# A change to a kernel

A Trainium2 kernel in raw Bass. Each change is traced through the code before it is run; then its result is given, and at the end why.

## The inputs

From the reference program:

~~~python
kernel_name = 'mk_xattn_seq_d2_seqx_r8_d05f78'
~~~

The reference program's inputs, by name, type and shape:

~~~text
x: float32 [16, 256, 160]
ctx_2048: float32 [16, 64, 256]
fside_S_0: float32 [256]
L0_xattn_W_q: float32 [160, 160]
L0_xattn_W_k: float32 [256, 160]
L0_xattn_W_v: float32 [256, 160]
L0_xattn_W_k_ip: float32 [256, 160]
L0_xattn_W_v_ip: float32 [256, 160]
L0_xattn_W_out: float32 [160, 160]
L0_xattn_b_out: float32 [160]
L1_xattn_Wq: float32 [160, 160]
L1_xattn_Wk: float32 [160, 256]
L1_xattn_Wv: float32 [160, 256]
L1_xattn_Wk_ip: float32 [160, 256]
L1_xattn_Wv_ip: float32 [160, 256]
L1_xattn_Wo: float32 [160, 160]
L1_xattn_bo: float32 [160]
~~~

## The kernel

This version passes the check below. Parts that the changes do not touch are left out, as marked.

~~~python
from contextlib import ExitStack
import numpy as np
import concourse.bass as bass
from concourse import mybir
F32 = mybir.dt.float32
BF16 = mybir.dt.bfloat16
ALU = mybir.AluOpType
ACT = mybir.ActivationFunctionType
AX_X = mybir.AxisListType.X
B, S, C, E, T = 16, 256, 160, 256, 64
H, D = 20, 8
N_IP = 4
PAIRS, R = H // 2, 2 * D
HC = C // 2
HP = PAIRS // 2
ROWS = B * S
NT = (T - N_IP, T)
# ... lines 18 to 23 left out
KR = 16 * len(Q_PARTS)
KM = KR + 4
V_COLS, NUM0, SUM0, QUAD0, VW_COLS = 16, 16, 24, 26, 32
KE = 2
IP_ROW = 32
Z1 = IP_ROW + H * N_IP
STEPS_UNROLLED = 4
N_G = 2 * B
C_ID, C_KHH, C_MV0, C_MV1, C_MHH0, C_MHH1, C_QSEL, C_MVH, C_ONE, C_END = np.cumsum(
    [0, 128, 2, 16, 16, 2, 2, VW_COLS, 2 * H, 128]).tolist()
def constants():
# ... lines 35 to 38 left out
    for layer, (mv, mhh) in enumerate(((C_MV0, C_MHH0), (C_MV1, C_MHH1))):
# ... lines 40 to 45 left out
    for half in range(2):
        for ch in range(HC):
            c[ch, C_MVH + half * H + (half * HC + ch) // D] = 1
    c[:, C_ONE:C_ONE + 128] = 1
    rows = np.zeros((2, 4, 128), np.float32)
    for layer in range(2):
        for part in range(2):
            for hh in range(2):
                rows[layer, 2 * part + hh, hh * NT[layer]:(hh + 1) * NT[layer]] = 1
    bf16 = mybir.dt.np(BF16)
    return c, rows.astype(bf16), np.eye(128).astype(bf16)
class At:
    def __init__(self, base, i=None):
        self.base, self.i = base, i
    def n(self, mul=1, add=0):
        v = self.base * mul + add
        return v if self.i is None else self.i * (STEPS_UNROLLED * mul) + v
    def block(self, mul=1, add=0):
        v = self.base // 2 * mul + add
        return v if self.i is None else self.i * (STEPS_UNROLLED // 2 * mul) + v
    def plus(self, k):
        return At(self.base + k, self.i)
    @property
    def layer(self):
        return self.base // B
def need(eng, sem, n):
    if not isinstance(n, int) or n > 0:
        eng.wait_ge(sem, n)
# ... lines 74 to 124 stand in the diff
            else:
                continue
            f = (w, t + d, k)
            order.append((t, f))
            plan[f] = bank, last.get(bank)
            last[bank] = f
    return order, plan
def xattn_kernel(nc, xT, ctxT, ctx0, ctx1, side, WQ, WK, WKIP, WV, WVIP, WO0, WREM, WOP, WO1, BO,
                 consts, ones_rows, ident16, outT):
    order, plan = bank_users()
    with ExitStack() as stack:
        def sb(name, shape, dt=F32):
            return stack.enter_context(nc.sbuf_tensor(name, shape, dt))
        def sem(name):
            return stack.enter_context(nc.semaphore(name))
        cst = sb("cst", [128, C_END])
        id16 = sb("id16", [128, 128], BF16)
        wq = [sb(f"wq{n}", [HC, 2, C]) for n in range(2)]
        wk = [sb(f"wk{n}", [128, KE, C]) for n in range(2)]
        wkip, wvip = sb("wkip", [128, KE, C]), sb("wvip", [128, KE, C])
        wv1 = sb("wv1", [128, KE, C])
        wo0 = sb("wo0", [128, C])
        wrem = sb("wrem", [Z1, C])
        wop = sb("wop", [HC, 2, C])
        wo1 = sb("wo1", [HC, 2, C])
# ... lines 150 to 153 left out
        kt = [sb(f"kt{n}", [HC, 2, B, T]) for n in range(2)]
# ... lines 155 to 158 left out
        qp = sb("qp", [HC, 3, 2, 2 * S], BF16)
        qr = sb("qr", [HC, 2 * S])
        kmk = sb("kmk", [HC, 2, 2, 128])
        kp = sb("kp", [HC, 3, 2, 2, 128], BF16)
        krem = sb("krem", [HC, 2, 2, 128])
# ... lines 164 to 167 left out
        mt = sb("mt", [4 * PAIRS, 2, S], BF16)
# ... lines 169 to 174 left out
        cw = sb("cw", [128, 2, KE, M2[0] + T + C])
        cw1 = sb("cw1", [128, 2, KE, M2[1]])
        vpb = sb("vpb", [HC, 2, 2, Z1])
        wz = sb("wz", [Z1, 2, C])
# ... lines 179 to 182 left out
        zt = sb("zt", [128, 2, S])
        e40 = sb("e40", [128, 8, 2 * H])
        e160 = sb("e160", [128, 3, 2 * H, N_IP])
        ps = stack.enter_context(nc.psum_tensor("ps", [128, 8, 512], F32))
        w_in, rest_in = sem("w_in"), sem("rest_in")
# ... lines 188 to 191 left out
        setup_ps, setup_sb, inv_step, simw_made = sem("setup_ps"), sem("setup_sb"), sem("inv_step"), sem("simw_made")
        q_ps, q_h, q_r, q_m, q_l = (sem(f"q_{n}") for n in ("ps", "h", "r", "m", "l"))
        k_mask, k_h, k_r, k_m, k_l = (sem(f"k_{n}") for n in ("mask", "h", "r", "m", "l"))
# ... lines 195 to 197 left out
        sc_ps, red_done, m_hi, m_lo, mt_ps, mt_sb = (
            sem(n) for n in ("sc_ps", "red_done", "m_hi", "m_lo", "mt_ps", "mt_sb"))
        st_ps, exp_done, u_ps, w_done, core_done = (sem(n) for n in ("st_ps", "exp_done", "u_ps", "w_done", "core_done"))
        vk_ps, v_made, sim_made, gram_made, simv_made = (
            sem(n) for n in ("vk_ps", "v_made", "sim_made", "gram_made", "simv_made"))
        vpb_made, vw_ps, wz_made = sem("vpb_made"), sem("vw_ps"), sem("wz_made")
        ot_sb, ot_ps, r_made, stat_made, z_made = (sem(n) for n in ("ot_sb", "ot_ps", "r_made", "stat_made", "z_made"))
# ... lines 205 to 207 left out
        pool_chain, act_chain = sem("pool_chain"), sem("act_chain")
        zt_ps, zt_sb, y_ps, y_sb, out_done = (sem(n) for n in ("zt_ps", "zt_sb", "y_ps", "y_sb", "out_done"))
        ident = cst[:, C_ID:C_ID + 128]
        def stats(lo, hi):
            return stat[:, :, :, lo:hi].rearrange("p t a c -> p (t a) c")
        def by_head(ap):
            return ap.rearrange("p (a h) -> p a h", h=2)
        def consumed(f, a):
            what, k = f[0], f[2]
            if what == "u":
                return w_done, a.n(5, k + 1)
            if what == "q":
                return q_r, a.n(1, 1)
            if what == "ot":
                return z_made, a.n(2, k + 1)
            if what == "sc":
                return red_done, a.n(6, 6 if k == 4 else k + 1)
            if what == "vk":
                return (gram_made if a.layer == 0 else v_made), a.n(1, 1)
            return {"mt": mt_sb, "zt": zt_sb, "vw": wz_made, "y": y_sb}[what], a.n(1, 1)
        def bank_of(what, a, k):
            return plan[what, a.base, k][0]
        def claim_bank(pe, what, a, k):
            if a.i is None:
                bank, before = plan[what, a.base, k]
                if before:
                    pe.wait_ge(*consumed(before, At(before[1])))
                return bank
            bank, before = plan[what, a.base + STEPS_UNROLLED, k]
            pe.wait_ge(*consumed(before, At(before[1] - STEPS_UNROLLED, a.i)))
            assert bank == plan[what, a.base, k][0]
            return bank
        def run(steps, stages, before_loop=None):
            def body(t):
                for what, d, k in stages_of(steps, t.base):
                    stages[what](t.plus(d), k)
            def program(eng):
                t = FIRST_STEP
                while t <= LAST_STEP:
                    if t in LOOPS:
                        if before_loop:
                            before_loop(t)
                        with eng.Fori(0, LOOPS[t]) as i:
                            for u in range(STEPS_UNROLLED):
                                body(At(t + u, i))
                        t += STEPS_UNROLLED * LOOPS[t]
                    else:
# ... lines 255 to 260 stand in the diff
            sp.dma_start(x[:, :, 0:2 * S], xT[:, :, 0:2 * S]).then_inc(x_in[0], 16)
            sp.dma_start(wq[0][:, :, :], WQ[0]).then_inc(w_in, 16)
            sp.dma_start(cst[:, :], consts).then_inc(w_in, 16)
            sp.dma_start(wvip[:, :, :], WVIP).then_inc(kv_in[1], 16)
            for n in range(2):
                for slot in range(2):
                    for b2 in range(2):
                        sp.dma_start(ks[n][KR:KM, slot, :, b2, :],
                                     ones_rows[n].unsqueeze(1).broadcast_to([4, PAIRS, 128])).then_inc(rows_in, 16)
            for n in range(2):
                sp.dma_start(cw[:, n, :, M2[0] + T:], WV[0]).then_inc(rest_in, 16)
            sp.dma_start(id16[:, :], ident16).then_inc(rest_in, 16)
            sp.dma_start(x[:, :, 2 * S:4 * S], xT[:, :, 2 * S:4 * S]).then_inc(x_in[1], 16)
            sp.dma_start(wk[1][:, :, :], WK[1]).then_inc(rest_in, 16)
            sp.dma_start(wop[:, :, :], WOP).then_inc(rest_in, 16)
            sp.dma_start(wrem[:, :], WREM).then_inc(rest_in, 16)
# ... lines 277 to 281 left out
            sp.dma_start(wv1[:, :, :], WV[1]).then_inc(rest_in, 16)
            sp.dma_start(x[:, :, 4 * S:], xT[:, :, 4 * S:]).then_inc(x_in[2], 16)
            def load_context(a, _):
                n = a.base % 2
                dst, src, first = ((cw[:, n, :, 0:M2[0] + T], ctx0, 0) if a.layer == 0
                                   else (cw1[:, n, :, :], ctx1, B))
                batch = fixed(sp, a.n(1, -first))
                need(sp, vk_ps, a.n(1, -1))
                sp.dma_start(dst, src[bass.ds(batch, 1)].rearrange("o p k t -> (o p) k t")).then_inc(cw_in[n], 16)
            def store(a, _):
                c = fixed(sp, a.n(S, -ROWS))
                sp.wait_ge(y_sb, a.n(1, 1))
                sp.dma_start(outT[:, :, bass.ds(c, S)], x[:, :, bass.ds(c, S)]).then_inc(out_done, 16)
            def stack_keys(a, _):
                sp.wait_ge(k_l, a.block(1, 1))
                slot = a.base // 2 % 2
                for j, part in enumerate(K_PARTS):
                    sp.dma_start(ks[a.layer][16 * j:16 * j + 16, slot, :, :, :], kp[:, part]).then_inc(k_stacked, 16)
            def stack_queries(a, _):
                sp.wait_ge(q_l, a.n(1, 1))
                slot = a.base // 2 % 2
                for j, part in enumerate(Q_PARTS):
                    sp.dma_start(qs[16 * j:16 * j + 16, slot, :, :], qp[:, part]).then_inc(q_stacked, 16)
            def stack_maxima(a, _):
                sp.wait_ge(mt_sb, a.n(1, 1))
                slot, b2 = a.base // 2 % 2, a.base % 2
                sp.dma_start(qs[KR:KM, slot, :, b2 * S:(b2 + 1) * S], mt[:, b2, :]).then_inc(m_stacked[b2], 16)
            run(SP_STEP, {"cwd": load_context, "outd": store, "kd": stack_keys, "qd": stack_queries,
                          "mtd": stack_maxima})(sp)
            sp.wait_ge(out_done, 16 * B)
        @block.tensor
        def _(pe):
            def accumulate(out, pairs_, sem_=None, **kw):
                for n, (l, r) in enumerate(pairs_):
                    last = nc.tensor.matmul(out, l, r, start=(n == 0), stop=(n == len(pairs_) - 1), **kw)
                if sem_ is not None:
                    last.then_inc(sem_, 1)
# ... lines 319 to 333 left out
            def setup(a, _):
# ... lines 335 to 337 left out
                pe.wait_ge(w_in, 32)
# ... lines 339 to 341 left out
            def keys1(a, _):
                pe.wait_ge(setup_sb, 8)
# ... lines 344 to 346 left out
            def q(a, _):
                half, lay = a.base % 2, a.layer
                if lay == 0:
                    if a.base == 0:
                        pe.wait_ge(w_in, 32)
                        pe.wait_ge(x_in[0], 16)
                    elif a.base == 2:
                        pe.wait_ge(x_in[1], 16)
                    elif a.base == 4:
                        pe.wait_ge(x_in[2], 16)
                else:
                    pe.wait_ge(y_sb, a.block(2, 2 - B))
                bank = claim_bank(pe, "q", a, 0)
                rows = bass.ds(a.block(2 * S, -lay * ROWS), 2 * S)
                accumulate(ps[0:HC, bank, :], [(wq[lay][:, h, half * HC:(half + 1) * HC], x[:, h, rows])
                                               for h in range(2)], q_ps)
            def sc(a, f):
                slot, b2 = a.base // 2 % 2, a.base % 2
                if f == 0:
                    pe.wait_ge(q_stacked, a.block(16 * len(Q_PARTS), 16 * len(Q_PARTS)))
                    pe.wait_ge(k_stacked, a.block(16 * len(K_PARTS), 16 * len(K_PARTS)))
                bank = claim_bank(pe, "sc", a, f)
                units = [(f // 2, 4 * (f % 2) + n) for n in range(4)] if f < 4 else [(n // 2, 8 + n % 2) for n in range(4)]
                for n, (tile, pair) in enumerate(units):
                    c = b2 * S + tile * 128
                    last = nc.tensor.matmul(ps[:, bank, n * 128:(n + 1) * 128], qs[0:KR, slot, pair, c:c + 128],
                                            ks[a.layer][0:KR, slot, pair, b2, :], start=True, stop=True)
                last.then_inc(sc_ps, 1)
            def mt_(a, _):
                pe.wait_ge(m_lo, a.n(1, 1))
                if a.base == 0:
# ... lines 378 to 384 stand in the diff
                slot, b2, m = a.base // 2 % 2, a.base % 2, M2[a.layer]
                if c == 0:
                    pe.wait_ge(m_stacked[b2], a.block(16, 16))
                    if a.base in (0, B):
                        pe.wait_ge(rows_in, 16 * 8)
                if a.base == 0 and c == 0:
                    pe.wait_ge(setup_sb, 12)
                need(pe, exp_done, a.n(5, c - 1))
                for n in range(2):
                    pair = 2 * c + n
                    last = nc.tensor.matmul(ps[0:m, 2 + (a.base + c) % 2, n * S:(n + 1) * S],
                                            ks[a.layer][0:KM, slot, pair, b2, 0:m],
                                            qs[0:KM, slot, pair, b2 * S:(b2 + 1) * S], start=True, stop=True)
                last.then_inc(st_ps, 1)
            def u(a, c):
# ... lines 400 to 402 left out
                need(pe, w_done, a.n(5, c - 1))
                nc.tensor.matmul(ps[0:M2[0], 4 + (a.base + c) % 2, :], gram[:, a.base % 2, :],
                                 pt[0:M2[0], a.base % 2, 2 * c:2 * c + 2, :].rearrange("p a b -> p (a b)"),
                                 start=True, stop=True).then_inc(u_ps, 1)
            def out_of(pair):
                j, grp = pair % 4, pair // 4
                return ps[32 * j:32 * j + VW_COLS, 6 + grp // 2, (grp % 2) * S:(grp % 2 + 1) * S]
            def group(grp):
                return range(4 * grp, min(4 * grp + 4, PAIRS))
            def pv(a, grp):
                if grp == 0:
                    need(pe, ot_sb, a.n(1, 0))
                    if a.base == 0:
                        pe.wait_ge(setup_sb, 12)
                    pe.wait_ge(v_made if a.layer else simv_made, a.n(1, 1))
                    if a.base in (0, B):
                        pe.wait_ge(vsum, 4)
                pe.wait_ge(exp_done, a.n(5, (2, 4, 5)[grp]))
                m = M2[a.layer]
                for pair in group(grp):
                    last = nc.tensor.matmul(out_of(pair), vb[a.layer][:, a.base % 2, pair, :],
                                            pt[0:m, a.base % 2, pair, :], start=(grp != 1),
                                            stop=(a.layer == 1), skip_group_check=True)
                if grp == 2 and a.layer == 1:
                    last.then_inc(core_done, 1)
            def quad(a, grp):
                pe.wait_ge(w_done, a.n(5, (2, 4, 5)[grp]))
                for pair in group(grp):
                    last = nc.tensor.matmul(out_of(pair), cst[0:M2[0], C_QSEL:C_QSEL + VW_COLS],
                                            wt[:, a.base % 2, pair, :], start=False, stop=True, skip_group_check=True)
                if grp == 2:
                    last.then_inc(core_done, 1)
            def vk(a, _):
                n = a.base % 2
                pe.wait_ge(cw_in[n], a.block(16, 16))
                if a.base in (0, B):
                    pe.wait_ge(rest_in, 16 * 12)
# ... lines 440 to 453 stand in the diff
                for grp in range(3):
                    p = 32 * len(group(grp))
                    last = nc.tensor.transpose(ps[:, bank, grp * 128:grp * 128 + p],
                                               ots[0:p, grp, tile * 128:(tile + 1) * 128], cst[0:p, C_ID:C_ID + p])
                last.then_inc(ot_ps, 1)
            def zt_(a, _):
                if a.layer == 0:
                    pe.wait_ge(ip_z, a.n(1, 1))
                pe.wait_ge(z_made, a.n(2, 2))
                bank = claim_bank(pe, "zt", a, 0)
                for tile in range(2):
                    for h, (lo, hi) in enumerate(((0, 128), (128, C + H * N_IP)) if a.layer == 0 else ((0, HC), (HC, C))):
                        last = nc.tensor.transpose(ps[0:hi - lo, bank, h * S + tile * 128:h * S + (tile + 1) * 128],
                                                   z[:, a.base % 2, tile, lo:hi], ident)
                last.then_inc(zt_ps, 1)
            def y(a, _):
                pe.wait_ge(zt_sb, a.n(1, 1))
                if a.layer == 0:
                    pe.wait_ge(wz_made, a.n(1, 1))
                bank = claim_bank(pe, "y", a, 0)
                for mh in range(2):
                    cols = slice(mh * HC, (mh + 1) * HC)
                    if a.layer == 0:
                        ops = [(wo0[:, cols], zt[:, 0, :]), (wz[:, a.base % 2, cols], zt[0:Z1, 1, :])]
                    else:
                        ops = [(wo1[:, h, cols], zt[0:HC, h, :]) for h in range(2)]
# ... lines 480 to 486 stand in the diff
        @block.scalar
        def _(act):
            nc.scalar.preload_act_table_set("natural_log_exp_and_others")
            for n in range(2):
                cols = slice(n * 8 * T, (n + 1) * 8 * T)
                act.dma_start(ca[:, :, cols], ctxT[:, :, cols]).then_inc(c_in[n], 16)
# ... lines 493 to 495 left out
            def keep_keys(layer, n, first):
                for half in range(2):
                    act.wait_ge(setup_ps, first + half)
                    nc.scalar.copy(kt[layer][:, half, 8 * n:8 * n + 8, 0:NT[layer]],
                                   ps[0:HC, 2 + 2 * half + n, :].rearrange("p (b t) -> p b t", t=T)[:, :, 0:NT[layer]]
                                   ).then_inc(setup_sb, 1)
            keep_keys(0, 0, 1)
            act.wait_ge(setup_ps, 4)
            for half in range(2):
                nc.scalar.copy(kt[0][:, half, :, T - N_IP:],
                               ps[0:HC, 6, half * 64:(half + 1) * 64].rearrange("p (b t) -> p b t", t=N_IP)).then_inc(setup_sb, 1)
            def setup(a, _):
                keep_keys(0, 1, 5)
                act.wait_ge(setup_ps, 9)
                nc.scalar.copy(vipt[:, :, :, :].rearrange("p h b t -> p (h b t)"), ps[0:HC, 7, 0:128]).then_inc(setup_sb, 1)
                nc.scalar.copy(inv[:, 0, :], ps[:, 7, 128:192]).then_inc(setup_sb, 1)
            def iplen(a, _):
# ... lines 513 to 516 left out
            def keys1(a, _):
                for n in range(2):
                    keep_keys(1, n, 10 + 2 * n)
            def otev(a, _):
# ... lines 521 to 523 left out
                nc.scalar.copy(ots[0:64, 2, :], ps[0:64, 7, 0:S]).then_inc(ot_sb, 1)
            def qh(a, _):
                half = a.base % 2
                act.wait_ge(q_ps, a.n(1, 1))
                need(act, q_stacked, a.block(16 * len(Q_PARTS), 0))
                nc.scalar.copy(qp[:, 0, half, :], ps[0:HC, bank_of("q", a, 0), :]).then_inc(q_h, 1)
            def qm(a, _):
                act.wait_ge(q_r, a.n(1, 1))
                nc.scalar.copy(qp[:, 1, a.base % 2, :], qr[:, :]).then_inc(q_m, 1)
            def kh(a, _):
                act.wait_ge(k_mask, a.block(1, 1))
                need(act, k_stacked, a.block(16 * len(K_PARTS), 0))
                nc.scalar.copy(kp[:, 0, :, :, :].rearrange("p a b c -> p (a b c)"), kmk[:, :, :, :].rearrange("p a b c -> p (a b c)")).then_inc(k_h, 1)
            def km(a, _):
                act.wait_ge(k_r, a.block(1, 1))
                nc.scalar.copy(kp[:, 1, :, :, :].rearrange("p a b c -> p (a b c)"), krem[:, :, :, :].rearrange("p a b c -> p (a b c)")).then_inc(k_m, 1)
            def exp(a, c):
                m = M2[a.layer]
                act.wait_ge(st_ps, a.n(5, c + 1))
                if c == 0:
                    need(act, core_done, a.n(1, -1))
                nc.scalar.activation(pt[0:m, a.base % 2, 2 * c:2 * c + 2, :].rearrange("p a b -> p (a b)"),
                                     ps[0:m, 2 + (a.base + c) % 2, :], ACT.Exp, scale=SCALE).then_inc(exp_done, 1)
            def rsq(a, _):
                act.wait_ge(ip_q2, a.n(1, 1))
                nc.scalar.activation(e40[:, 2, :], e40[:, 1, :], ACT.Ln).then_inc(act_chain, 1)
                act.wait_ge(act_chain, a.n(1, 2))
                nc.scalar.activation(e40[:, 3, :], e40[:, 2, :], ACT.Exp, scale=-0.5).then_inc(ip_rsq, 1)
            def ipe(a, _):
                act.wait_ge(ip_less, a.n(1, 1))
                nc.scalar.activation(e160[:, 2, :, :], e160[:, 1, :, :], ACT.Exp).then_inc(ip_exp, 1)
# ... lines 555 to 561 stand in the diff
                bank = bank_of("zt", a, 0)
                if a.layer == 0:
                    nc.scalar.copy(zt[:, 0, :], ps[:, bank, 0:S])
                    nc.scalar.copy(zt[0:Z1, 1, :], ps[0:Z1, bank, S:2 * S]).then_inc(zt_sb, 1)
                else:
                    nc.scalar.copy(zt[0:HC, :, :], ps[0:HC, bank, :].rearrange("p (a b) -> p a b", a=2)).then_inc(zt_sb, 1)
            run(ACT_STEP, {"otev": otev, "qh": qh, "qm": qm, "kh": kh, "km": km, "exp": exp, "rsq": rsq, "ipe": ipe,
                           "mtev": mtev, "ztev": ztev, "setup": setup, "iplen": iplen, "keys1": keys1})(act)
        @block.vector
        def _(dve):
            for n in range(2):
                nc.vector.memset(vb[n][:, :, :, :], 0.0).then_inc(zeroed, 1)
            nc.vector.memset(vpb[:, :, :, 0:IP_ROW], 0.0).then_inc(zeroed, 1)
            dve.wait_ge(c_in[0], 32)
            dve.wait_ge(c_in[1], 16)
            ipc = ca[:, :, :].rearrange("p k (b t) -> p k b t", t=T)[:, :, :, T - N_IP:]
            for e in range(KE):
                last = nc.vector.tensor_tensor(ipsq[:, e, :].rearrange("p (b t) -> p b t", t=N_IP), ipc[:, e], ipc[:, e], ALU.mult)
            last.then_inc(sq_made, 1)
            dve.wait_ge(w_in, 32)
            dve.wait_ge(zeroed, 3)
            for n, col in ((0, C_MHH0), (1, C_MHH1)):
                for ring in range(2):
                    nc.vector.tensor_copy(vb[n][:, ring, :, SUM0:SUM0 + 2],
                                          cst[0:M2[n], col:col + 2].unsqueeze(1).broadcast_to([M2[n], PAIRS, 2])).then_inc(vsum, 1)
            def qr_(a, _):
                half = a.base % 2
                dve.wait_ge(q_h, a.n(1, 1))
                need(dve, q_l, a.n(1, 0))
                nc.vector.tensor_tensor(qr[:, :], ps[0:HC, bank_of("q", a, 0), :], qp[:, 0, half, :],
                                        ALU.subtract).then_inc(q_r, 1)
            def w(a, c):
# ... lines 594 to 597 left out
                nc.vector.tensor_tensor(wt[:, r, 2 * c:2 * c + 2, :].rearrange("p a b -> p (a b)"),
                                        ps[0:M2[0], 4 + (a.base + c) % 2, :],
                                        pt[0:M2[0], r, 2 * c:2 * c + 2, :].rearrange("p a b -> p (a b)"),
                                        ALU.mult).then_inc(w_done, 1)
            def on(a, tile):
                dve.wait_ge(ot_ps, a.n(2, tile + 1))
                o = ps[:, bank_of("ot", a, tile), 0:PAIRS * VW_COLS].rearrange("p (a c) -> p a c", c=VW_COLS)
# ... lines 605 to 612 left out
                nc.vector.tensor_tensor(z[:, a.base % 2, tile, 0:C].rearrange("p (a b c) -> p a b c", b=2, c=D),
                                        o[:, :, 0:R].rearrange("p a (b c) -> p a b c", c=D),
                                        rs[:, tile, :, :].unsqueeze(3).broadcast_to([128, PAIRS, 2, D]),
                                        ALU.mult).then_inc(z_made, 1)
            def red(a, f):
                nt = NT[a.layer]
# ... lines 619 to 629 left out
            def neg(a, _):
# ... lines 631 to 633 left out
                nc.vector.tensor_scalar(mc[:, :, 0, :, :], src, -1.0, None, ALU.mult).then_inc(m_hi, 1)
                dve.wait_ge(m_hi, a.n(1, 1))
                for tile in range(2):
                    last = nc.vector.scalar_tensor_tensor(mc[:, tile, 1, :, :], src[:, tile], -1.0, mc[:, tile, 0, :, :],
                                                          ALU.mult, ALU.subtract)
                last.then_inc(m_lo, 1)
            def ipa(a, _):
                dve.wait_ge(stat_made, a.n(2, 2))
                need(dve, ip_fused, a.n(1, 0))
                nc.vector.scalar_tensor_tensor(by_head(e40[:, 0, :]), stats(8, 10), EPS2, stats(8, 10),
                                               ALU.mult, ALU.mult).then_inc(ip_least, 1)
# ... lines 645 to 648 left out
                nc.vector.tensor_scalar(e40[:, 0, :], e40[:, 1, :], -0.5, None, ALU.mult).then_inc(ip_half, 1)
            def ipm(a, _):
                dve.wait_ge(ip_fused, a.n(1, 1))
                nc.vector.tensor_reduce(e40[:, 7, :], e160[:, 0, :, :], AX_X, ALU.max).then_inc(ip_max, 1)
            def ipr(a, _):
                dve.wait_ge(ip_exp, a.n(1, 1))
                nc.vector.tensor_reduce(e40[:, 5, :], e160[:, 2, :, :], AX_X, ALU.add).then_inc(ip_sum, 1)
                dve.wait_ge(ip_sum, a.n(1, 1))
                nc.vector.reciprocal(e40[:, 6, :], e40[:, 5, :]).then_inc(ip_rec, 1)
            def vprep(a, _):
# ... lines 659 to 665 stand in the diff
                                        ALU.mult).then_inc(v_made, 1)
                if lay:
                    return
                if a.base == 0:
                    dve.wait_ge(simw_made, 1)
                need(dve, simv_made, a.n(1, 0))
                nc.vector.tensor_tensor(sim8[:, :, :], o[:, NT[0]:T].unsqueeze(1).broadcast_to([m, 2, N_IP]),
                                        simw[:, bass.ds(a.n(), 1), :, :].rearrange("p o h n -> p (o h) n"),
                                        ALU.mult).then_inc(sim_made, 1)
                nc.vector.tensor_tensor(gram[:, r, :].rearrange("p (h t) -> p h t", h=2),
                                        o[:, 0:NT[0]].unsqueeze(1).broadcast_to([m, 2, NT[0]]),
                                        cst[0:m, C_MHH0:C_MHH0 + 2].unsqueeze(2).broadcast_to([m, 2, NT[0]]),
                                        ALU.mult).then_inc(gram_made, 1)
                dve.wait_ge(sim_made, a.n(1, 1))
                nc.vector.tensor_copy(vb[0][:, r, :, NUM0:NUM0 + 8],
                                      sim8[:, :, :].rearrange("p a b -> p (a b)").unsqueeze(1).broadcast_to([m, PAIRS, 8])
                                      ).then_inc(simv_made, 1)
# ... lines 683 to 689 stand in the diff
                bank = bank_of("y", a, 0)
                rows = bass.ds(a.n(S, -a.layer * ROWS), S)
                for mh in range(2):
# ... lines 693 to 699 stand in the diff
            tt = nc.gpsimd.tensor_tensor
            def iplen(a, _):
                pool.wait_ge(setup_sb, 8)
                nc.gpsimd.tensor_scalar(inv[:, 0, :], inv[:, 0, :], EPS2, None, ALU.max).then_inc(inv_step, 1)
                pool.wait_ge(inv_step, 2)
                tt(inv[:, 2, :], inv[:, 1, :], inv[:, 1, :], ALU.mult).then_inc(inv_step, 1)
                pool.wait_ge(inv_step, 3)
                tt(inv[:, 2, :], inv[:, 2, :], inv[:, 0, :], ALU.mult).then_inc(inv_step, 1)
                pool.wait_ge(inv_step, 4)
                nc.gpsimd.tensor_scalar(inv[:, 2, :], inv[:, 2, :], -0.5 * SEM_SCALE, 1.5 * SEM_SCALE,
                                        ALU.mult, ALU.add).then_inc(inv_step, 1)
                pool.wait_ge(inv_step, 5)
                tt(inv[:, 3, :], inv[:, 2, :], inv[:, 1, :], ALU.mult).then_inc(inv_step, 1)
                pool.wait_ge(inv_step, 6)
                pool.wait_ge(w_in, 32)
                for hh in range(2):
# ... lines 716 to 755 stand in the diff
            IPC = 7
            def ipb(a, _):
                pool.wait_ge(ip_half, a.n(1, 1))
                pool.wait_ge(ip_rsq, a.n(1, 1))
                r, r2, r15 = e40[:, 3, :], e40[:, 4, :], e40[:, 2, :]
                raw = ipraw[:, a.base % 4, :, :, :].rearrange("p t a (h n) -> p (t a h) n", n=N_IP)
                ins = tt(r2, r, r, ALU.mult)
                nc.gpsimd.tensor_scalar(r15, r, 1.5, None, ALU.mult)
                nc.gpsimd.tensor_scalar(e160[:, 1, :, :], raw, SCALE, None, ALU.mult)
                linked(a, IPC, 1, ins)
                linked(a, IPC, 2, tt(r2, r2, e40[:, 0, :], ALU.mult))
                linked(a, IPC, 3, tt(r2, r2, r, ALU.mult))
                linked(a, IPC, 4, tt(r2, r2, r15, ALU.add))
                linked(a, IPC, 5, tt(e160[:, 0, :, :].rearrange("p (a h) n -> p a h n", h=2),
                                     stats(0, 8).rearrange("p a (h n) -> p a h n", h=2),
                                     by_head(r2).unsqueeze(3).broadcast_to([128, 2 * PAIRS, 2, N_IP]), ALU.mult))
                tt(e160[:, 0, :, :], e160[:, 0, :, :], e160[:, 1, :, :], ALU.add).then_inc(ip_fused, 1)
            def ipd(a, _):
                pool.wait_ge(ip_max, a.n(1, 1))
                tt(e160[:, 1, :, :], e160[:, 0, :, :], e40[:, 7, :].unsqueeze(2).broadcast_to([128, 2 * H, N_IP]),
                   ALU.subtract).then_inc(ip_less, 1)
            def ipz(a, _):
# ... lines 778 to 781 left out
                linked(a, IPC, 6, tt(share, share, fside[:, :].unsqueeze(2).broadcast_to([128, 2, H]), ALU.mult))
                need(pool, zt_ps, a.n(1, -1))
                for tile in range(2):
                    ins = tt(z[:, a.base % 2, tile, C:].rearrange("p (a n) -> p a n", n=N_IP), e160[:, 2, tile * H:(tile + 1) * H, :],
                             e40[:, 6, tile * H:(tile + 1) * H].unsqueeze(2).broadcast_to([128, H, N_IP]), ALU.mult)
# ... lines 787 to 790 left out
            def vpb_(a, _):
                if a.base == 0:
                    pool.wait_ge(zeroed, 3)
                need(pool, vw_ps, a.n(1, -1))
                for half in range(2):
                    last = tt(vpb[:, a.base % 2, half, IP_ROW:].rearrange("p (h n) -> p h n", n=N_IP),
                              vipt[:, half, bass.ds(a.n(), 1), :].broadcast_to([HC, H, N_IP]),
# ... lines 798 to 804 stand in the diff
           L1_xattn_Wo, L1_xattn_bo):
    import concourse.bacc as bacc
    from concourse.bass_utils import run_bass_kernel_spmd
    def tiles(w, p):
        w = np.asarray(w)
        return w.reshape(-1, p, w.shape[1]).transpose(1, 0, 2)
    perm = np.arange(C).reshape(HP, 2, R).transpose(1, 2, 0).ravel()
    wq0, wq1 = np.asarray(L0_xattn_W_q)[:, perm], np.asarray(L1_xattn_Wq).T[:, perm]
    wk0, wk1 = np.asarray(L0_xattn_W_k)[:, perm], np.asarray(L1_xattn_Wk).T[:, perm]
    ctx = np.asarray(ctx_2048).transpose(0, 2, 1).reshape(B, KE, 128, T).transpose(0, 2, 1, 3)
    text = ctx[..., :NT[0]]
    wo = np.asarray(L0_xattn_W_out)
    wrem = np.zeros((Z1, C), np.float32)
    wrem[:C - 128] = wo[128:]
    consts, ones_rows, ident16 = constants()
    data = {
        "xT": np.asarray(x).reshape(ROWS, 2, HC).transpose(2, 1, 0),
        "ctxT": ctx.transpose(1, 2, 0, 3).reshape(128, KE, B * T),
        "ctx0": np.concatenate([text, text, ctx], axis=3),
        "ctx1": np.concatenate([ctx, ctx], axis=3),
        "side": np.asarray(fside_S_0).reshape(2, 128).T,
# ... lines 826 to 828 left out
        "WV": np.stack([tiles(L0_xattn_W_v, 128), tiles(np.asarray(L1_xattn_Wv).T, 128)]),
# ... lines 830 to 849 left out
~~~

## The check

Each version is built for the chip and then run in the instruction-level simulator with its race detector on. The run must end, and the outputs must be finite and agree with the reference within bounds. A version can fail by a data race, a semaphore race, a deadlock, NaN or inf, wrong values, a read of memory that it has not written, or a refusal by the build. The simulator fills memory that was never written with NaN and refuses most reads of bytes that still belong to an earlier tile. The race detector takes semaphore waits and drains, with what follows from them, as order. Queue order serves between TensorE's matmuls and transposes, except in the row-tile case below; on another engine it does not order a compute instruction's write after an earlier compute instruction's read, whatever the distance. It also counts as data races, when nothing orders them, two engines on one PSUM bank and 32-partition quadrant, reads included; two matmuls from different row tiles of one tiling mode into one bank and quadrant; and two Pool instructions in which different Q7 cores both read or both write the same 16 partitions, the cores being counted from each operand's start partition. A wait on an engine's compute instruction covers its earlier compute instructions. Most reads of SBUF or PSUM bytes last written under another tensor's name are refused, padding included.

## Change 1, to the kernel above

~~~diff
--- before.py
+++ after.py
@@ -74,51 +74,64 @@
 def fixed(eng, v):
     return v if isinstance(v, int) else eng.snap(v)
 PE_STEP = [
-    [("st", 0, 0), ("st", 0, 1), ("y", -2, 0), ("u", 0, 0), ("st", 0, 2), ("q", 3, 0), ("setup", 3, 0), ("u", 0, 1),
-     ("sc", 1, 0), ("st", 0, 3), ("sc", 1, 1), ("u", 0, 2), ("pv", 0, 0), ("sc", 1, 2), ("st", 0, 4), ("quad", 0, 0),
-     ("sc", 1, 3), ("u", 0, 3), ("sc", 1, 4), ("ot", -1, 0), ("u", 0, 4), ("pv", 0, 1), ("ot", -1, 1), ("keys1", 1, 0),
-     ("vk", 1, 0), ("vw", -1, 0), ("mt", 1, 0), ("quad", 0, 1), ("zt", -1, 0), ("pv", 0, 2), ("quad", 0, 2)],
-    [("st", 0, 0), ("st", 0, 1), ("sc", 1, 0), ("sc", 1, 1), ("ot", -1, 0), ("ot", -1, 1), ("st", 0, 2), ("sc", 1, 2),
-     ("sc", 1, 3), ("st", 0, 3), ("vk", 1, 0), ("q", 3, 0), ("st", 0, 4), ("sc", 1, 4), ("pv", 0, 0), ("mt", 1, 0),
-     ("y", -2, 0), ("vw", -1, 0), ("pv", 0, 1), ("zt", -1, 0), ("pv", 0, 2)]]
+    [("sc", 1, 0), ("sc", 1, 1), ("sc", 1, 2), ("sc", 1, 3), ("sc", 1, 4), ("mt", 1, 0), ("q", 3, 0), ("vk", 1, 0),
+     ("setup", 2, 0), ("keys1", 2, 0)],
+    [("st", 0, 0), ("st", 0, 1), ("q", 3, 0), ("ot", -1, 0), ("u", 0, 0), ("st", 0, 2), ("vk", 1, 0),
+     ("ot", -1, 1), ("u", 0, 1), ("sc", 1, 0), ("st", 0, 3), ("u", 0, 2), ("sc", 1, 1), ("pv", 0, 0), ("st", 0, 4),
+     ("zt", -2, 0), ("vw", -1, 0), ("u", 0, 3), ("sc", 1, 2), ("quad", 0, 0), ("sc", 1, 3), ("u", 0, 4),
+     ("sc", 1, 4), ("pv", 0, 1), ("y", -2, 0), ("mt", 1, 0), ("quad", 0, 1), ("pv", 0, 2), ("quad", 0, 2)],
+    [("st", 0, 0), ("st", 0, 1), ("sc", 1, 0), ("sc", 1, 1), ("st", 0, 2), ("q", 3, 0), ("sc", 1, 2), ("sc", 1, 3),
+     ("ot", -1, 0), ("st", 0, 3), ("ot", -1, 1), ("pv", 0, 0), ("zt", -2, 0), ("sc", 1, 4), ("st", 0, 4),
+     ("vk", 1, 0), ("pv", 0, 1), ("mt", 1, 0), ("vw", -1, 0), ("y", -2, 0), ("pv", 0, 2)]]
 ACT_STEP = [
-    [("exp", 0, 0), ("exp", 0, 1), ("qh", 3, 0), ("kh", 3, 0), ("exp", 0, 2), ("qm", 3, 0), ("exp", 0, 3), ("km", 3, 0),
-     ("setup", 3, 0), ("iplen", 2, 0), ("exp", 0, 4), ("rsq", -1, 0), ("keys1", 1, 0), ("ipe", -1, 0), ("mtev", 1, 0),
-     ("ztev", -1, 0), ("otev", 0, 0)],
-    [("exp", 0, 0), ("exp", 0, 1), ("rsq", -1, 0), ("ipe", -1, 0), ("exp", 0, 2), ("kh", 3, 0), ("exp", 0, 3), ("qh", 3, 0),
-     ("exp", 0, 4), ("qm", 3, 0), ("km", 3, 0), ("mtev", 1, 0), ("ztev", -1, 0), ("otev", 0, 0)]]
+    [("mtev", 1, 0), ("kh", 3, 0), ("km", 3, 0), ("qh", 3, 0), ("qm", 3, 0), ("setup", 2, 0), ("iplen", 2, 0),
+     ("keys1", 2, 0)],
+    [("exp", 0, 0), ("exp", 0, 1), ("ipe", -2, 0), ("qh", 3, 0), ("exp", 0, 2), ("qm", 3, 0), ("exp", 0, 3),
+     ("kh", 3, 0), ("exp", 0, 4), ("ztev", -2, 0), ("rsq", -1, 0), ("km", 3, 0), ("mtev", 1, 0), ("otev", 0, 0)],
+    [("exp", 0, 0), ("exp", 0, 1), ("ipe", -2, 0), ("exp", 0, 2), ("qh", 3, 0), ("exp", 0, 3), ("qm", 3, 0),
+     ("exp", 0, 4), ("ztev", -2, 0), ("kh", 3, 0), ("km", 3, 0), ("mtev", 1, 0), ("rsq", -1, 0), ("otev", 0, 0)]]
 DVE_STEP = [
-    [("ysb", -2, 0), ("w", 0, 0), ("qr", 3, 0), ("w", 0, 1), ("red", 1, 0), ("red", 1, 1), ("w", 0, 2), ("red", 1, 2),
-     ("red", 1, 3), ("w", 0, 3), ("red", 1, 4), ("neg", 1, 0), ("on", -1, 0), ("w", 0, 4), ("on", -1, 1), ("vprep", 1, 0),
-     ("ipa", -1, 0), ("wz", -1, 0), ("ipm", -1, 0), ("ipr", -1, 0)],
-    [("red", 1, 0), ("red", 1, 1), ("on", -1, 0), ("on", -1, 1), ("ipa", -1, 0), ("red", 1, 2), ("red", 1, 3),
-     ("ipm", -1, 0), ("vprep", 1, 0), ("qr", 3, 0), ("red", 1, 4), ("neg", 1, 0), ("ipr", -1, 0), ("ysb", -2, 0), ("wz", -1, 0)]]
+    [("red", 1, 0), ("red", 1, 1), ("red", 1, 2), ("red", 1, 3), ("red", 1, 4), ("neg", 1, 0), ("kr", 3, 0),
+     ("kl", 3, 0), ("qr", 3, 0), ("ql", 3, 0), ("kmask", 4, 0), ("vprep", 1, 0)],
+    [("ipm", -2, 0), ("on", -1, 0), ("qr", 3, 0), ("w", 0, 0), ("on", -1, 1), ("ipr", -2, 0), ("vprep", 1, 0),
+     ("w", 0, 1), ("red", 1, 0), ("ipa", -1, 0), ("w", 0, 2), ("red", 1, 1), ("wz", -1, 0), ("red", 1, 2),
+     ("w", 0, 3), ("red", 1, 3), ("w", 0, 4), ("red", 1, 4), ("neg", 1, 0), ("ysb", -2, 0)],
+    [("ipm", -2, 0), ("red", 1, 0), ("red", 1, 1), ("ipr", -2, 0), ("qr", 3, 0), ("red", 1, 2), ("red", 1, 3),
+     ("on", -1, 0), ("on", -1, 1), ("ipa", -1, 0), ("red", 1, 4), ("neg", 1, 0), ("vprep", 1, 0), ("wz", -1, 0),
+     ("ysb", -2, 0)]]
 POOL_STEP = [
-    [("ql", 3, 0), ("kr", 3, 0), ("kl", 3, 0), ("iplen", 2, 0), ("vpb", -1, 0), ("ipb", -1, 0), ("ipd", -1, 0),
-     ("ipz", -1, 0), ("kmask", 4, 0)],
-    [("ipb", -1, 0), ("ipd", -1, 0), ("kr", 3, 0), ("vpb", -1, 0), ("ipz", -1, 0), ("ql", 3, 0), ("kl", 3, 0), ("kmask", 4, 0)]]
-SP_STEP = [[("cwd", 2, 0), ("qd", 3, 0), ("mtd", 1, 0), ("kd", 3, 0), ("outd", -2, 0)],
-           [("cwd", 2, 0), ("outd", -2, 0), ("mtd", 1, 0), ("qd", 3, 0), ("kd", 3, 0)]]
+    [("iplen", 2, 0)],
+    [("ipd", -2, 0), ("ipz", -2, 0), ("ql", 3, 0), ("kr", 3, 0), ("ipb", -1, 0), ("vpb", 0, 0), ("kl", 3, 0),
+     ("kmask", 4, 0)],
+    [("ipd", -2, 0), ("ipz", -2, 0), ("ql", 3, 0), ("kr", 3, 0), ("ipb", -1, 0), ("vpb", 0, 0), ("kl", 3, 0),
+     ("kmask", 4, 0)]]
+SP_STEP = [
+    [("cwd", 2, 0), ("qd", 3, 0), ("mtd", 1, 0), ("kd", 3, 0)],
+    [("qd", 3, 0), ("cwd", 2, 0), ("mtd", 1, 0), ("kd", 3, 0), ("outd", -2, 0)],
+    [("qd", 3, 0), ("cwd", 2, 0), ("mtd", 1, 0), ("kd", 3, 0), ("outd", -2, 0)]]
 FILLS = ("q", "ot", "sc", "vk", "mt", "zt", "vw", "y")
+SMALL_FILLS, SMALL0 = ("vk", "vw", "mt"), 256
 SHARED_BANKS = ((0, 1), (0, 1, 4, 5))
 LAYER0_ONLY = ("u", "quad", "vw", "w", "wz", "rsq", "ipe", "ipr", "ipa", "ipb", "ipm", "ipd", "vpb", "ipz")
 LAYER1_ONLY = ("outd",)
 BY_BLOCK = ("kh", "km", "kmask", "kr", "kl", "kd")
 ONCE = ("setup", "iplen", "keys1")
 FIRST_STEP, LAST_STEP = -4, N_G + 1
-LOOPS = {3: 2, B + 2: 2}
+LOOPS = {4: 2, B + 2: 2}
 def present(what, g):
     if not 0 <= g < N_G or (what in BY_BLOCK and g % 2) or (what == "qd" and g % 2 == 0) or (what in ONCE and g):
         return False
     return not ((what in LAYER0_ONLY and g >= B) or (what in LAYER1_ONLY and g < B))
 def stages_of(steps, t):
-    return [(w, d, k) for w, d, k in steps[t >= B] if present(w, t + d)]
+    return [(w, d, k) for w, d, k in steps[0 if t < 0 else 1 if t < B else 2] if present(w, t + d)]
 def bank_users():
     order, plan, last, turn = [], {}, {}, 0
     for t in range(FIRST_STEP, LAST_STEP + 1):
         banks = SHARED_BANKS[t >= B]
         for w, d, k in stages_of(PE_STEP, t):
-            if w in FILLS:
+            if w in SMALL_FILLS:
+                bank = 7
+            elif w in FILLS:
                 bank, turn = banks[turn % len(banks)], turn + 1
             elif w == "u":
                 bank = 4 + (t + d + k) % 2
@@ -255,6 +268,42 @@
                         body(At(t))
                         t += 1
             return program
+        def splits(eng, tt):
+            def kmask(a, _):
+                lay, nt = a.layer, NT[a.layer]
+                if a.base == 0:
+                    eng.wait_ge(w_in, 32)
+                    eng.wait_ge(setup_sb, 4)
+                elif a.base == 2:
+                    eng.wait_ge(setup_sb, 6)
+                elif a.base == B:
+                    eng.wait_ge(setup_sb, 12)
+                need(eng, k_l, a.block(1, 0))
+                bs = bass.ds(a.n(1, -lay * B), 2)
+                mask = cst[0:HC, C_KHH:C_KHH + 2].unsqueeze(1).unsqueeze(3)
+                for half in range(2):
+                    out = kmk[:, half, :, :]
+                    last = tt(out[:, :, 0:2 * nt].rearrange("p b (h t) -> p b h t", h=2),
+                              kt[lay][:, half, bs, 0:nt].unsqueeze(2).broadcast_to([HC, 2, 2, nt]),
+                              mask.broadcast_to([HC, 2, 2, nt]), ALU.mult)
+                    if lay == 0:
+                        last = tt(out[:, :, 2 * nt:].rearrange("p b (h t) -> p b h t", h=2),
+                                  kt[0][:, half, bs, nt:T].unsqueeze(2).broadcast_to([HC, 2, 2, N_IP]),
+                                  mask.broadcast_to([HC, 2, 2, N_IP]), ALU.mult)
+                last.then_inc(k_mask, 1)
+            def flat(ap):
+                return ap.rearrange("p a b c -> p (a b c)")
+            def kr(a, _):
+                eng.wait_ge(k_h, a.block(1, 1))
+                tt(flat(krem[:, :, :, :]), flat(kmk[:, :, :, :]), flat(kp[:, 0, :, :, :]), ALU.subtract).then_inc(k_r, 1)
+            def kl(a, _):
+                eng.wait_ge(k_m, a.block(1, 1))
+                tt(flat(kp[:, 2, :, :, :]), flat(krem[:, :, :, :]), flat(kp[:, 1, :, :, :]), ALU.subtract).then_inc(k_l, 1)
+            def ql(a, _):
+                half = a.base % 2
+                eng.wait_ge(q_m, a.n(1, 1))
+                tt(qp[:, 2, half, :], qr[:, :], qp[:, 1, half, :], ALU.subtract).then_inc(q_l, 1)
+            return {"kmask": kmask, "kr": kr, "kl": kl, "ql": ql}
         block = stack.enter_context(nc.Block())
         @block.sync
         def _(sp):
@@ -378,7 +427,7 @@
                     pe.wait_ge(rest_in, 16 * 12)
                 bank = claim_bank(pe, "mt", a, 0)
                 for tile in range(2):
-                    last = nc.tensor.matmul(ps[0:4 * PAIRS, bank, tile * 128:(tile + 1) * 128],
+                    last = nc.tensor.matmul(ps[0:4 * PAIRS, bank, SMALL0 + tile * 128:SMALL0 + (tile + 1) * 128],
                                             mc[:, tile].rearrange("p a b c -> p (a b c)"), id16[:, :], start=True, stop=True)
                 last.then_inc(mt_ps, 1)
             def st(a, c):
@@ -440,14 +489,14 @@
                 bank = claim_bank(pe, "vk", a, 0)
                 m = M2[a.layer]
                 if a.layer == 0:
-                    accumulate(ps[0:m, bank, 0:T + C], [(cw[:, n, e, 0:m], cw[:, n, e, m:m + T + C])
+                    accumulate(ps[0:m, bank, SMALL0:SMALL0 + T + C], [(cw[:, n, e, 0:m], cw[:, n, e, m:m + T + C])
                                                         for e in range(KE)], vk_ps)
                 else:
-                    accumulate(ps[0:m, bank, 0:C], [(cw1[:, n, e, :], wv1[:, e, :]) for e in range(KE)], vk_ps)
+                    accumulate(ps[0:m, bank, SMALL0:SMALL0 + C], [(cw1[:, n, e, :], wv1[:, e, :]) for e in range(KE)], vk_ps)
             def vw(a, _):
                 pe.wait_ge(vpb_made, a.n(1, 1))
                 bank = claim_bank(pe, "vw", a, 0)
-                accumulate(ps[0:Z1, bank, 0:C], [(vpb[:, a.base % 2, h, :], wop[:, h, :]) for h in range(2)], vw_ps)
+                accumulate(ps[0:Z1, bank, SMALL0:SMALL0 + C], [(vpb[:, a.base % 2, h, :], wop[:, h, :]) for h in range(2)], vw_ps)
             def ot(a, tile):
                 pe.wait_ge(ot_sb, a.n(1, 1))
                 bank = claim_bank(pe, "ot", a, tile)
@@ -480,7 +529,7 @@
                     accumulate(ps[0:HC, bank, mh * S:(mh + 1) * S], ops, y_ps if mh else None)
             def settle(t):
                 last = {plan[f][0]: f for step, f in order if step < t}
-                for bank in SHARED_BANKS[t >= B]:
+                for bank in SHARED_BANKS[t >= B] + (7,):
                     pe.wait_ge(*consumed(last[bank], At(last[bank][1])))
             run(PE_STEP, {"q": q, "sc": sc, "mt": mt_, "st": st, "u": u, "pv": pv, "quad": quad, "vk": vk, "vw": vw,
                           "ot": ot, "zt": zt_, "y": y, "setup": setup, "keys1": keys1}, settle)(pe)
@@ -555,7 +604,7 @@
             def mtev(a, _):
                 act.wait_ge(mt_ps, a.n(1, 1))
                 need(act, m_stacked[a.base % 2], a.block(16, 0))
-                nc.scalar.copy(mt[:, a.base % 2, :], ps[0:4 * PAIRS, bank_of("mt", a, 0), 0:S]).then_inc(mt_sb, 1)
+                nc.scalar.copy(mt[:, a.base % 2, :], ps[0:4 * PAIRS, bank_of("mt", a, 0), SMALL0:]).then_inc(mt_sb, 1)
             def ztev(a, _):
                 act.wait_ge(zt_ps, a.n(1, 1))
                 need(act, y_ps, a.n(1, 0))
@@ -659,7 +708,7 @@
                 m, r, lay = M2[a.layer], a.base % 2, a.layer
                 dve.wait_ge(vk_ps, a.n(1, 1))
                 need(dve, core_done, a.n(1, -1))
-                o = ps[0:m, bank_of("vk", a, 0), :]
+                o = ps[0:m, bank_of("vk", a, 0), SMALL0:]
                 mv, v0 = (C_MV1, 0) if lay else (C_MV0, T)
                 nc.vector.tensor_tensor(vb[lay][:, r, :, 0:R], o[:, v0:v0 + C].rearrange("p (a c) -> p a c", c=R),
                                         cst[0:m, mv:mv + R].unsqueeze(1).broadcast_to([m, PAIRS, R]),
@@ -683,7 +732,7 @@
             def wz_(a, _):
                 dve.wait_ge(vw_ps, a.n(1, 1))
                 need(dve, y_ps, a.n(1, -1))
-                nc.vector.tensor_tensor(wz[:, a.base % 2, :], ps[0:Z1, bank_of("vw", a, 0), 0:C], wrem[:, :],
+                nc.vector.tensor_tensor(wz[:, a.base % 2, :], ps[0:Z1, bank_of("vw", a, 0), SMALL0:SMALL0 + C], wrem[:, :],
                                         ALU.add).then_inc(wz_made, 1)
             def ysb(a, _):
                 dve.wait_ge(y_ps, a.n(1, 1))
@@ -693,7 +742,7 @@
                     last = nc.vector.scalar_tensor_tensor(x[:, mh, rows], ps[0:HC, bank, mh * S:(mh + 1) * S],
                                                           bo[:, a.layer, mh:mh + 1], x[:, mh, rows], ALU.add, ALU.add)
                 last.then_inc(y_sb, 1)
-            run(DVE_STEP, {"qr": qr_, "w": w, "on": on, "red": red, "neg": neg, "ipa": ipa, "ipm": ipm, "ipr": ipr, "vprep": vprep,
+            run(DVE_STEP, {**splits(dve, nc.vector.tensor_tensor), "qr": qr_, "w": w, "on": on, "red": red, "neg": neg, "ipa": ipa, "ipm": ipm, "ipr": ipr, "vprep": vprep,
                            "wz": wz_, "ysb": ysb})(dve)
         @block.gpsimd
         def _(pool):
@@ -716,40 +765,6 @@
                     last = nc.gpsimd.tensor_scalar(simw[:, :, hh, :], inv[0:M2[0], 3, :].rearrange("p (b n) -> p b n", n=N_IP),
                                                    cst[0:M2[0], C_MHH0 + hh:C_MHH0 + hh + 1], None, ALU.mult)
                 last.then_inc(simw_made, 1)
-            def kmask(a, _):
-                lay, nt = a.layer, NT[a.layer]
-                if a.base == 0:
-                    pool.wait_ge(w_in, 32)
-                    pool.wait_ge(setup_sb, 4)
-                elif a.base == 2:
-                    pool.wait_ge(setup_sb, 6)
-                elif a.base == B:
-                    pool.wait_ge(setup_sb, 12)
-                need(pool, k_l, a.block(1, 0))
-                bs = bass.ds(a.n(1, -lay * B), 2)
-                mask = cst[0:HC, C_KHH:C_KHH + 2].unsqueeze(1).unsqueeze(3)
-                for half in range(2):
-                    out = kmk[:, half, :, :]
-                    last = tt(out[:, :, 0:2 * nt].rearrange("p b (h t) -> p b h t", h=2),
-                              kt[lay][:, half, bs, 0:nt].unsqueeze(2).broadcast_to([HC, 2, 2, nt]),
-                              mask.broadcast_to([HC, 2, 2, nt]), ALU.mult)
-                    if lay == 0:
-                        last = tt(out[:, :, 2 * nt:].rearrange("p b (h t) -> p b h t", h=2),
-                                  kt[0][:, half, bs, nt:T].unsqueeze(2).broadcast_to([HC, 2, 2, N_IP]),
-                                  mask.broadcast_to([HC, 2, 2, N_IP]), ALU.mult)
-                last.then_inc(k_mask, 1)
-            def flat(ap):
-                return ap.rearrange("p a b c -> p (a b c)")
-            def kr(a, _):
-                pool.wait_ge(k_h, a.block(1, 1))
-                tt(flat(krem[:, :, :, :]), flat(kmk[:, :, :, :]), flat(kp[:, 0, :, :, :]), ALU.subtract).then_inc(k_r, 1)
-            def kl(a, _):
-                pool.wait_ge(k_m, a.block(1, 1))
-                tt(flat(kp[:, 2, :, :, :]), flat(krem[:, :, :, :]), flat(kp[:, 1, :, :, :]), ALU.subtract).then_inc(k_l, 1)
-            def ql(a, _):
-                half = a.base % 2
-                pool.wait_ge(q_m, a.n(1, 1))
-                tt(qp[:, 2, half, :], qr[:, :], qp[:, 1, half, :], ALU.subtract).then_inc(q_l, 1)
             def linked(a, per, k, ins):
                 ins.then_inc(pool_chain, 1)
                 pool.wait_ge(pool_chain, a.n(per, k))
@@ -798,7 +813,7 @@
                               cst[0:HC, C_MVH + half * H:C_MVH + (half + 1) * H].unsqueeze(2).broadcast_to([HC, H, N_IP]),
                               ALU.mult)
                 last.then_inc(vpb_made, 1)
-            run(POOL_STEP, {"kmask": kmask, "kr": kr, "kl": kl, "ql": ql, "ipb": ipb, "ipd": ipd,
+            run(POOL_STEP, {**splits(pool, tt), "ipb": ipb, "ipd": ipd,
                             "ipz": ipz, "vpb": vpb_, "iplen": iplen})(pool)
 def kernel(x, ctx_2048, fside_S_0, L0_xattn_W_q, L0_xattn_W_k, L0_xattn_W_v, L0_xattn_W_k_ip, L0_xattn_W_v_ip,
            L0_xattn_W_out, L0_xattn_b_out, L1_xattn_Wq, L1_xattn_Wk, L1_xattn_Wv, L1_xattn_Wk_ip, L1_xattn_Wv_ip,
~~~

### Trace

1. The hunks, in order.
- Step tables: a third list for t < 0; `zt`, `ipe`, `ipm`, `ipr`, `ipd`, `ipz`, `ztev` move to -2, `vpb` to 0, `setup` and `keys1` to 2; first loop starts at 4; `vk`, `vw`, `mt` get bank 7.
- `splits`: `kmask`, `kr`, `kl`, `ql` become shared by DVE (t < 0) and Pool (t >= 0); semaphores `k_mask`, `k_r`, `k_l`, `q_l`.
- `mt_`, `vk`, `vw`: outputs start at column 256 of bank 7.
- `settle`: also waits on bank 7's last fill.
- `mtev`, `vprep`, `wz_`: read from column 256.
- DVE and Pool `run` tables take `splits`; Pool's own copies are removed.

2. Shapes. `mt` writes columns 256:512, `vk` 256:480 (T + C = 224), `vw` 256:416. All lie inside one 512-column bank. The operands of `splits` are SBUF only, legal on both engines.

3. Who else uses bank 7? `out_of(pair)` for grp 2 gives bank `6 + 2 // 2` = 7, columns 0:256, pairs 8 and 9, partitions 0:64. `otev` reads it on ACT: `ps[0:64, 7, 0:S]`. `setup` also reads `ps[:, 7, 128:192]` on ACT. None of `pv`, `quad`, `otev`, `setup` appears in the printed branches of `bank_users`, so `claim_bank` chains only `vk`, `vw`, `mt` among themselves. The Trainium skill, "PSUM — Partial Sum Buffer", states that two engines on one bank and quadrant collide even at disjoint columns, reads included. Column 256 therefore separates nothing.

4. Prologue by hand, PE.
- t = -4: nothing present. t = -3: q(0). t = -2: q(1), setup(0), keys1(0). t = -1: sc(0, 0..4), mt(0), q(2), vk(0).
- DVE: t = -4 kmask(0); t = -3 kr(0), kl(0), qr(0), ql(0); t = -2 qr(1), ql(1), kmask(2); t = -1 red, neg, kr(2), kl(2), qr(2), ql(2), vprep(0).
- ACT: t = -3 kh(0), km(0), qh(0), qm(0); t = -2 qh(1), qm(1), setup, iplen, keys1; t = -1 mtev(0), kh(2), km(2), qh(2), qm(2).
- kmask(0) needs `setup_sb` 4, from the first `keep_keys` (2) and the two copies from bank 6 (2), issued before the steps. kmask(2) needs 6, from ACT `setup`, which needs only PE `setup` after q(1). kh(2) needs `k_stacked` from kd(0) at SP t = -3. qh(2) needs `q_stacked` from qd(1) at t = -2. No cycle shows here. The bank handling of `setup` and `keys1` (lines 319 to 346) is left out.

5. mt(0) against ACT `setup` reading bank 7. mt(0) follows sc(0), which waits `q_stacked` and `k_stacked`; those follow qm(1) and km(0), both before ACT `setup`. `m_lo` comes from DVE neg(0), which follows kmask(2) in DVE order, and that waited `setup_sb` 6 only; the bank-7 copies are increments 7 and 8. PE `keys1` at t = -2 has `pe.wait_ge(setup_sb, 8)` and precedes mt(0) on PE. That line closes it.

6. vk(0) at t = -1: its predecessor in bank 7 is mt(0), so `claim_bank` waits `mt_sb` 1. vprep(0) waits `vk_ps` 1. Ordered.

7. Step t = 0 on PE. vk(1) claims after vk(0): `gram_made` 1. `gram` is the last instruction of vprep that reads `o`, so the claim is sound. vw(-1) is absent. mt(1) claims after vk(1): `gram_made` 2. Then come quad(0,1), pv(0,2), quad(0,2).

8. Is pv(0,2) ordered against mtev(1)? mt(1) increments `mt_ps` to 2; ACT mtev(1) waits `mt_ps` 2 and `m_stacked`, then reads `ps[0:40, 7, 256:]`, quadrants 0 and 1. PE pv(0,2) waits only `exp_done` at `a.n(5, 5)` = 5, that is exp(0,4), which stands before mtev in ACT's list: exp(0,4), ztev, rsq, km, mtev, otev. quad(0,1) waits `w_done` 4 and quad(0,2) waits `w_done` 5. w(0,4) on DVE precedes neg(1), which mt(1) already waited on through `m_lo`, so neither wait can follow mtev(1). pv(0,2) writes `ps[0:32, 7, 0:256]` and `ps[32:64, 7, 0:256]`. No printed wait between mt(1) and quad(0,2) names `mt_sb`. In the other direction mtev(1) does not wait on `core_done` 1: exp's `need(act, core_done, a.n(1, -1))` concerns earlier steps, and otev(0) comes after mtev. A PE write and an ACT read share bank 7, quadrants 0 and 1, unordered in both directions. This is the conflict the check counts, present on any schedule, first at t = 0.

9. The same pattern one step on. At t = 1 vk(2) claims after mt(1): `mt_sb` 2. otev(0) follows mtev(1) on ACT and reads bank 7. PE ot(0,0) stands before vk(2) in the layer-0 list and waits `ot_sb` 1, which orders otev(0) first. In the layer-1 list ot(-1) also precedes vk. That pair is closed. Steps t = 5 and t = 15 repeat step 8's order mt, quad, pv(2). In the layer-1 list pv(0,2) follows mt(1) again; y(-2) between them waits `zt_sb` from ztev, which precedes mtev on ACT, so the conflict persists to t = 30.

10. Written-bits. pv with grp 2 has `start=True`, clearing bank 7's bits on each pair's own quadrant; quad(0,2) follows directly with no `vk`, `vw` or `mt` between, so accumulation holds. Clearing touches bits, not mt's data.

11. Could the build refuse first? `claim_bank` asserts `bank == plan[what, a.base, k][0]` in loops. Layer 0 rotates q, ot×2, sc×5, zt, y: 10 fills per step over 2 banks, periodic. Layer 1 has the same 10 over 4 banks; 4 steps make 40, periodic. The first loop covers t = 4..11, with q(t+3) up to 14 and kmask up to 14, all layer 0. The plan lookup for base + 4 covers t = 8..11. The second loop covers t = 18..25; at t = 18 the -2 stages have g = 16, layer 1, and vw(17) is absent. Bank 7's predecessor for vk there is mt of the step before, in both trips. The assertion holds.

12. Semaphores now incremented by two engines. `q_l`: DVE gives 1..3, Pool from ql(3), which waits `q_m` 4, behind qr(3), which waited `q_l` 3. `k_mask`: Pool kmask(4) waits `k_l` 2 from DVE kl(2). `k_r`, `k_l`: Pool kr(4) waits `k_h` 3, behind kmask(4). The increments stay in sequence. For ql(2) on DVE writing `qp[:, 2]` after qd(1)'s read, `q_m` 3 follows qh(2), which waited `q_stacked`.

13. Moved stages. ztev(g) waits `y_ps` g; y(g-1) ran a step earlier, and zt(-2) precedes y(-2) on PE. vpb(g) waits `vw_ps` g-1, vw(g-2) of the previous step. vpb(0) reads `vipt` (`setup_sb` 7); Pool iplen earlier waited `setup_sb` 8. ipz(g) waits `zt_ps` g-1, satisfied a step earlier. `stat`, rewritten by on(-1) while ipb of the previous batch reads it, is governed by lines 605 to 612, left out. DVE ipm(-2) precedes on(-1) and waits `ip_fused`, which covers ipb's read of `stats(0, 8)`.

14. Weighing. No printed line makes the build refuse, and the prologue shows no cycle. The bank-7 conflict of step 8 between pv(0,2)/quad(0,2) on PE and mtev(1) on ACT has no ordering wait and arises at t = 0, before any later fault could show. The run is expected to stop on a data race, a PSUM bank conflict.

Verdict before the run: it fails with a data race (chance of passing: 4 in 100).

### Result

The version failed with a data race.

~~~text
PsumBankConflict: PSUM bank conflict (core 0): Activation READ(ps) and the earlier PE WRITE(ps) both use PSUM bank 7, partitions 0-31, and nothing orders them: the earlier instruction is PE instruction #116 and engine Activation is only synchronized with PE instructions through #109.
Prior Instruction I-664 :  PE Matmult wait:S[w_done]>=5 out=[dt.float32@ps_set+3584:[[4096, 32], [1, 256]]] in=[dt.float32@wt_set+2048:[[5120, 120], [1, 256]], dt.float32@cst_set+166:[[366, 120], [1, 32]]] start_tensor_calc=False stop_tensor_calc=True tile_size=(128, 32) tile_position=(0, 0) 
Current Instruction I-3611 : ACT TensorCopy wait:S[mt_ps]>=2 out=[dt.bfloat16@mt_set+256:[[512, 40], [1, 256]]] in=[dt.float32@ps_set+3840:[[4096, 40], [1, 256]]]  update:S[mt_sb]++1
~~~

## Trying a fix

Step 8 found it: `w_done`>=5 marks `quad(0, 2)`, `mt_ps`>=2 marks `mtev(1)`, both on bank 7, partitions 0-31. `pv(16, 2)` likewise misses the read by `wz_(15)`. Grp 2 must join bank 7's chain, consumed by `otev`; one plan entry covers whichever small fill comes before.

~~~diff
--- before.py
+++ after.py
@@ -130,5 +130,5 @@
         banks = SHARED_BANKS[t >= B]
         for w, d, k in stages_of(PE_STEP, t):
-            if w in SMALL_FILLS:
+            if w in SMALL_FILLS or (w == "pv" and k == 2):
                 bank = 7
             elif w in FILLS:
@@ -232,4 +232,6 @@
             if what == "q":
                 return q_r, a.n(1, 1)
+            if what == "pv":
+                return ot_sb, a.n(1, 1)
             if what == "ot":
                 return z_made, a.n(2, k + 1)
@@ -468,4 +470,6 @@
                         pe.wait_ge(vsum, 4)
                 pe.wait_ge(exp_done, a.n(5, (2, 4, 5)[grp]))
+                if grp == 2:
+                    claim_bank(pe, "pv", a, 2)
                 m = M2[a.layer]
                 for pair in group(grp):
~~~

`pv(g, 2)` now waits for `mt_sb` g+2, or `wz_made` 16 at g = 16; the next `vk` waits for `ot_sb`. `mtev(g+1)` stands before `otev(g)` on ACT, so no cycle appears, and g = 31 claims after `mt(31)`. Both loops keep a period of four. The risk lies in left-out waits, above all those of `on` and `otev`, against the stages moved to -2; none looks unordered from the printed lines. Chance of passing: 80 in 100.

The patched version passed the check.

The run confirms that chaining group 2 in bank 7 removes the conflict in the simulator; the patched version was not run on a chip. The patch cures the fault: PE now waits for `mtev(g+1)` before `pv(g, 2)`, and for `wz_(15)` before `pv(16, 2)`. Moving `mt` behind group 2 in `PE_STEP`, with a wait for `otev`, would not do by itself: `mtev(g+1)` stands before `otev(g)` on ACT, so the two engines would wait for each other. "g = 31 claims after `mt(31)`" is false: its predecessor is `pv(30, 2)`, so it waits `ot_sb` 31.

## Why change 1 failed

The rule comes from the Trainium skill, "PSUM — Partial Sum Buffer": two engines on one bank and quadrant collide even at disjoint columns. Before the change `mt` and `vw` rotated through the shared banks, so no such pair existed. On a chip, where the two overlap in time, this raises `PSUM_COLLISION` and the reader mostly gets wrong data.

The trace in hindsight. Step 8 decided it, and step 3 supplied the bank-and-quadrant rule.

Step 8 is false in one detail that does not change its conclusion: mtev(1) does not wait on `m_stacked`, because `a.block(16, 0)` is 0 for batch 1 and `need` emits no wait for 0. Step 9 is false at t = 16: vw(15) stands between mt(17) and pv(16, 2) and claims bank 7 after mt(17), so PE waits `mt_sb` 18 and mtev(17) is ordered first; what is unordered there is wz(15) on DVE. Step 13 miscounts one distance: `zt_ps` g-1 comes from zt(g-2), two steps before ipz(g), so the wait is still met.

Steps 4 and 13 rested on left-out lines (`setup`, `keys1`, `on`). The failing run was built, which confirms step 11; the patched version, with the same step tables, settles the prologue and the shared semaphores for the simulator. The conflicts after t = 0 were not run by themselves, since the failing run stopped at the first.

To carry over. When a matmul output moves into free columns of a PSUM bank already in use, list every writer and reader of that bank and quadrant, including those outside the bank-claim chain, and find what orders each two of these accesses that come from different engines, reads included; disjoint columns order nothing.
